# A change to a kernel

A Trainium2 kernel in raw Bass. Each change is traced through the code before it is run; then its result is given, and at the end why.

## The inputs

From the reference program:

~~~python
kernel_name = 'mk_gnn_resnorm_d4_gnn_r32_6e6a53'
~~~

The reference program's inputs, by name, type and shape:

~~~text
x: float32 [3125, 16]
src: int32 [103125]
dst: int32 [103125]
edge_attr_16: float32 [103125, 16]
edge_attr_8: float32 [103125, 8]
edge_type_230: int32 [103125]
edge_type_8: int32 [103125]
node_vec1: float32 [3125, 1]
L1_gnn_W1: float32 [8, 16, 32]
L1_gnn_root1: float32 [16, 32]
L1_gnn_b1: float32 [32]
L1_gnn_W2: float32 [8, 32, 16]
L1_gnn_root2: float32 [32, 16]
L1_gnn_b2: float32 [16]
L2_gnn_rel_weight: float32 [230, 16, 16]
L2_gnn_loop_weight: float32 [16, 16]
L2_gnn_rel_emb: float32 [230, 16]
L3_gnn_W_msg_tp: float32 [16, 8, 16]
L3_gnn_W_msg_lin: float32 [16, 16]
L3_gnn_W_upd_tp: float32 [16, 16, 16]
L3_gnn_W_upd_lin: float32 [16, 16]
~~~

## The kernel

This version passes the check below. Parts that the changes do not touch are left out, as marked.

~~~python
from contextlib import ExitStack
import concourse.bass as bass
from concourse import mybir
F32 = mybir.dt.float32
BF16 = mybir.dt.bfloat16
I32 = mybir.dt.int32
ALU = mybir.AluOpType
ACT = mybir.ActivationFunctionType
AX_X = mybir.AxisListType.X
RMAX = bass.bass_isa.ReduceOp.max
P = 128
N_NODES = 3125
N_EDGES = 103125
NW = -(-N_NODES // P)
T = -(-N_EDGES // P)
G = 13
NG = T // G
assert T % G == 0 and NG % 2 == 0
ON_CHIP = {"l1a": 4}
FEED = 3
MAX_ON = max(ON_CHIP.values())
RUN = 3
RUNS = -(-G // RUN)
D = 16
# ... lines 25 to 27 left out
A8 = 8
BANK = 512
# ... lines 30 to 33 left out
F = D + 1
# ... lines 35 to 49 left out
CH = (TAB + D) // 8
# ... lines 51 to 62 left out
NHALF = 2 * NG
SUB_MAX = 7
# ... lines 65 to 73 left out
def build(nc, x, dst, src, src_flat, dst_flat, first_flat, tile_first, attr16, attr8, rel230, rel8, w1, root1, b1, w2,
          root2, b2, relw, loopw, relemb, wz, lin_diag, upd_diag, ulin_diag, out):
    x_table = nc.dram_tensor("x_table", [P * NW, D], F32, kind="Internal").ap()
    y_table = nc.dram_tensor("y_table", [P * NW * R1, D], F32, kind="Internal").ap()
    t_table = nc.dram_tensor("t_table", [P * NW * R2, D], F32, kind="Internal").ap()
    z_nodes = nc.dram_tensor("z_nodes", [P * NW, D], F32, kind="Internal").ap()
    near_rows = nc.dram_tensor("near_rows", [P, T], BF16, kind="Internal").ap()
    window_rows = nc.dram_tensor("window_rows", [P, T], BF16, kind="Internal").ap()
# ... lines 82 to 84 left out
    with ctx:
        def sb(name, shape, dt=F32):
            return ctx.enter_context(nc.sbuf_tensor(name, shape, dt))
        def sem(name):
            return ctx.enter_context(nc.semaphore(name))
        edge_keys = sb("edge_keys", [P, 6 * T])
        rel_f, rel230_f, dst_key, dst_blk, dst_key0, dst_blk0 = [edge_keys[:, i * T:(i + 1) * T] for i in range(6)]
        first_off0 = sb("first_off0", [P, NG, RUNS], I32)
        select0 = sb("select0", [BN0, P + SHIFT0])
        inv_rel = sb("inv_rel", [P, NW, R1])
        inv_T = sb("inv_T", [NB_HALF, 2, P])
        src_lane = sb("src_lane", [P, T])
        src_win = sb("src_win", [P, T])
        src_row = sb("src_row", [P, T])
        src_blk8 = sb("src_blk8", [P, T])
        first_off_z = sb("first_off_z", [P, NG, RUNS], I32)
        count_c = sb("count_c", [P, BLK8], BF16)
        gather_row = sb("gather_row", [P, T], I32)
        first_off = sb("first_off", [P, NG, RUNS], I32)
        big = sb("big", [P, T * D])
        weights_big = sb("weights_big", [P, TAB + D])
# ... lines 106 to 112 stand in the diff
        sq_e = sb("sq_e", [P, G, D])
        msg = sb("msg", [P, 2, G, D + 1])
        col = {n: sb("e_" + n, [P, G]) for n in ("ss", "ssc", "z", "t", "rz", "u", "a", "q", "f")}
        count = sb("count", [P, 2 * P])
        select = sb("select", [P, R1 + 1, P + SHIFT])
        lane = sb("lane", [P, P])
        part = sb("part", [P, 1])
        ident = sb("ident", [P, P])
        zeros = sb("zeros", [P, BANK])
        flag = sb("flag", [P, 4])
        flag_i = sb("flag_i", [P, 1], I32)
        tick = sb("tick", [P, 1])
        part_i = sb("part_i", [P, 3], I32)
        part_f = sb("part_f", [P, 3 + R1])
        w1_sb = sb("w1_sb", [P, H1])
# ... lines 128 to 149 left out
        acc = ctx.enter_context(nc.psum_tensor("acc", [P, 7 * BANK], F32))
        misc = ctx.enter_context(nc.psum_tensor("misc", [P, BANK], F32))
# ... lines 152 to 168 left out
        attr8_sb = big[:, 0:T * A8].rearrange("p (t d) -> p t d", d=A8)
# ... lines 170 to 172 left out
        late = T * A8
# ... lines 174 to 176 left out
        product = big[:, late + 5200:late + 5200 + SUB_MAX * P]
# ... lines 178 to 183 left out
        tail = [edge_keys[:, s * 2240 + 1792:s * 2240 + 1792 + SUB_MAX * P // 2].bitcast(BF16) for s in range(2)]
# ... lines 185 to 193 left out
        hot_dst = [select[:, :, :].rearrange("p r e -> p (r e)")[:, s * G * P // 2:(s + 1) * G * P // 2].bitcast(BF16)
                   for s in range(2)]
        msg_pre = [rows[:, s, :, :].rearrange("p k d -> p (k d)")[:, 0:SUB_MAX * D] for s in range(2)]
        msg_l3 = [msg[:, s, :, :].rearrange("p k d -> p (k d)")[:, 0:SUB_MAX * D] for s in range(2)]
        hot8 = [hot_small[:, s * SUB_MAX * LO8:(s + 1) * SUB_MAX * LO8] for s in range(2)]
        own = T * A8
# ... lines 200 to 209 left out
        flat_i = hot_flat[:, 0:T].bitcast(I32)
        flat_b = hot_flat[:, T:T + T // 2].bitcast(BF16)
        own_flat = 2 * T
        dst_flat_i = hot_flat[:, own_flat:own_flat + T].bitcast(I32)
        first_flat_i = big[:, 0:T].bitcast(I32)
        near_b = rows[:, :, :, :].rearrange("p s k d -> p (s k d)")[:, 0:T // 2].bitcast(BF16)
        window_b = msg[:, :, :, :].rearrange("p s k d -> p (s k d)")[:, 0:T // 2].bitcast(BF16)
        near_row = [hot_flat[:, s * G * P:s * G * P + G * P // 2].bitcast(BF16) for s in range(2)]
        window_row = [hot_flat[:, s * G * P + G * P // 2:(s + 1) * G * P].bitcast(BF16) for s in range(2)]
        int_a = moving[:, 0, 0:T].bitcast(I32)
        int_b = moving[:, 0, T:2 * T].bitcast(I32)
        int_c = moving[:, 0, 2 * T:3 * T].bitcast(I32)
        int_d = moving[:, 0, 3 * T:4 * T].bitcast(I32)
        int_e = moving[:, 1, 0:T].bitcast(I32)
        int_t = moving[:, 1, T:2 * T].bitcast(I32)
        flt_w = moving[:, 1, 2 * T:3 * T]
        flt_t = moving[:, 1, 3 * T:4 * T]
        flt_u = moving[:, 1, T:2 * T]
        s_edges = sem("edges_loaded")
        s_attr16 = sem("attr16_loaded")
        s_weights = sem("weights_loaded")
        s_attr8 = sem("attr8_loaded")
        s_consts = sem("constants_ready")
        s_iota = sem("iotas_ready")
        s_violation = sem("violation_ready")
        s_allviol = sem("violation_reduced")
        s_flag = sem("flag_ready")
        s_dve = sem("vector_step")
        s_toact = sem("node_operand_ready")
# ... lines 239 to 252 stand in the diff
        s_used = {ph: sem(f"messages_used_{ph}") for ph in PH}
        s_wready = {ph: sem(f"wide_ready_{ph}") for ph in PH}
        s_wused = {ph: sem(f"wide_used_{ph}") for ph in PH}
        s_step = {ph: sem(f"message_step_{ph}") for ph in PH}
        s_summed = sem("sums_complete")
        s_sumread = sem("sums_read")
        s_norm = sem("squared_norms_ready")
        s_tanh = sem("tanh_ready")
        s_stat = sem("table_operand_ready")
        s_tabps = sem("table_product_ready")
        s_ev_a = sem("table_evacuated_by_scalar")
# ... lines 264 to 269 stand in the diff
        s_zrest = sem("z_rest_ready")
        s_zmid = sem("z_mid_ready")
        s_zlow = sem("z_low_ready")
        s_wz = sem("window_one_hot_ready")
        s_wzused = sem("window_one_hot_used")
        s_zg = sem("z_gathered")
        s_prod = sem("z_times_attr_ready")
        s_pre = sem("message_sum_ready")
        s_silu = sem("message_silu_ready")
        s_hot8 = sem("src_low_one_hot_ready")
        s_spread = sem("spread_message_ready")
        s_rest = sem("spread_rest_ready")
        s_tail = sem("spread_tail_ready")
        s_away = sem("src_block_distance_ready")
# ... lines 284 to 305 left out
        def pairs(eng, body, peel=2, tail=0):
            for g in range(peel):
                body(g, g % 2, g // 2)
            with eng.Fori(peel // 2, (NG - tail) // 2) as i:
                body(2 * i, 0, i)
                body(2 * i + 1, 1, i)
            for g in range(NG - tail, NG):
                body(g, g % 2, g // 2)
# ... lines 314 to 320 left out
        def later(g):
            return not isinstance(g, int) or g >= 2
        def not_first(g):
            return not isinstance(g, int) or g >= 1
        def has_next(g, n=1):
            return not isinstance(g, int) or g + n < NG
        def at(g):
            return bass.ds(g * G, G)
        COLUMNS = {"l1a": D, "l1b": D, "l2": F}
# ... lines 330 to 342 left out
        def _(sp):
            for to, frm in ((int_a, dst), (int_b, src), (int_c, rel8), (int_d, rel230),
                            (int_e, tile_first.partition_broadcast(P))):
                sp.dma_start(to, frm).then_inc(s_edges, 16)
# ... lines 347 to 351 left out
            for to, frm in ((w1_sb[:, :], w1), (root1_sb[0:D, :], root1), (root1_sb[D:D + 1, :], b1),
# ... lines 353 to 358 left out
                sp.dma_start(to, frm).then_inc(s_weights, 16)
# ... lines 360 to 362 left out
            sp.dma_start(window_rows, window_b).then_inc(s_lstored, 16)
            sp.wait_ge(s_lanes, 3)
            sp.dma_start(near_rows, near_b).then_inc(s_lstored, 16)
            sp.dma_start(big[:, :], attr16).then_inc(s_attr16, 16)
            sp.wait_ge(s_table, 1)
            sp.dma_start(x_table.rearrange("(p w) d -> p (w d)", p=P),
# ... lines 369 to 379 left out
            def load_lanes(ph):
                n = ON_CHIP[ph]
                flat = lane_rows.rearrange("(o p) t -> o (p t)", o=1).rearrange("o (g e) -> o g e", g=NG)
                def load(g, s, i):
                    if later(g):
                        sp.wait_ge(s_hotT[ph], g - 1)
                    frm = flat[:, bass.ds(g, 1), (G - n) * P:].rearrange("o g e -> o (g e)")
                    sp.dma_start(lane_row[s][:, 0:n * P], frm.partition_broadcast(P)).then_inc(s_lrow[ph][s], 16)
                pairs(sp, load)
            load_lanes("l1a")
            sp.wait_ge(s_table, 2)
            sp.dma_start(y_table.rearrange("(p w) d -> p (w d)", p=P), moving[:, 0, 0:WIDE]).then_inc(s_written, 16)
            t_rows = t_table.rearrange("(p w r) d -> p w (r d)", p=P, w=NW)
            def store(w, s, i):
                sp.wait_ge(s_ev_a, 4 * (w + 1))
                sp.wait_ge(s_ev_v, 4 * (w + 1))
                sp.dma_start(t_rows[:, bass.ds(w, 1), :], stage[s][:, None, :]).then_inc(s_tabst[s], 16)
            windows(sp, store)
            sp.wait_ge(s_tabst[0], 16 * (NW // 2 + 1))
            sp.wait_ge(s_tabst[1], 16 * (NW // 2))
            sp.dma_start(big[:, 0:T * A8], attr8).then_inc(s_attr8, 16)
            sp.wait_ge(s_table, 3)
            sp.dma_start(z_nodes.rearrange("(w p) d -> p w d", p=P), xc[:, :, :]).then_inc(s_written, 16)
# ... lines 403 to 415 stand in the diff
            sp.wait_ge(s_done, 16)
        @block.gpsimd
        def _(pool):
            nc.gpsimd.iota(count[:, :], [[1, 2 * P]], base=0, channel_multiplier=0,
                           allow_small_or_imprecise_dtypes=True)
            nc.gpsimd.iota(lane[:, :], [[1, P]], base=0, channel_multiplier=0, allow_small_or_imprecise_dtypes=True)
            nc.gpsimd.iota(part[:, :], [[0, 1]], base=0, channel_multiplier=1,
                           allow_small_or_imprecise_dtypes=True)
            nc.gpsimd.iota(count_c[:, :], [[1, BLK8]], base=-HALF8, channel_multiplier=0,
# ... lines 425 to 453 stand in the diff
                    pool.wait_ge(s_tabps, 8 * (w - 1))
                nc.gpsimd.tensor_copy(stat[:, s, :], tan_stack_T[:, bass.ds(w, 1), :].rearrange("p o e -> p (o e)")
                                      ).then_inc(s_stat, 1)
            windows(pool, operand)
# ... lines 458 to 470 stand in the diff
                if not isinstance(q, int) or q >= 2:
                    pool.wait_ge(s_used3, q - 1)
                nc.gpsimd.tensor_tensor(rest[h][:, 0:n * P], spread[h][:, 0:n * P], upper(spread[h])[:, 0:n * P],
                                        ALU.subtract).then_inc(s_rest, 1)
# ... lines 475 to 491 stand in the diff
            def function(out_, in_, func, scale=1.0):
                served[0] += 1
                act.wait_ge(s_toact, served[0])
                nc.scalar.activation(out_, in_, func, scale=scale).then_inc(s_fromact, 1)
            function(s_["g"][:, :], s_["f"][:, :], ACT.Sqrt)
            function(s_["d"][:, :], s_["c"][:, :], ACT.Sqrt)
            function(s_["d"][:, :], s_["c"][:, :], ACT.Sqrt)
            function(s_["c"][:, :], s_["b"][:, :], ACT.Sqrt, scale=C)
            function(s_["g"][:, :], s_["f"][:, :], ACT.Ln)
            def evacuate(w, s, i):
                if later(w):
                    act.wait_ge(s_tabst[s], 16 * i)
                for c in (0, 2, 4, 6):
                    act.wait_ge(s_tabps, 8 * w + c + 1)
# ... lines 506 to 514 left out
            pairs(act, hyperbolic)
# ... lines 516 to 523 left out
            def silu(q, h):
                n = (SUB[h][1] - SUB[h][0]) * D
                act.wait_ge(s_pre, q + 1)
                if not isinstance(q, int) or q >= 2:
                    act.wait_ge(s_spread, q - 1)
                nc.scalar.activation(msg_l3[h][:, 0:n], msg_pre[h][:, 0:n], ACT.Silu,
                                     scale=float((D * A8) ** -0.5)).then_inc(s_silu, 1)
            def distance(g):
                if not_first(g):
                    act.wait_ge(s_hoteven, g)
                for k in range(SUB_MAX):
                    last = nc.scalar.activation(away[:, k * BLK8:(k + 1) * BLK8], count_c[:, :], ACT.Abs, scale=-1.0,
                                                bias=src_blk8[:, bass.ds(g * G + k, 1)])
                last.then_inc(s_away, 1)
            def one_hot(g, s):
                act.wait_ge(s_away, g + 1)
                if later(g):
                    act.wait_ge(s_used3, 2 * g - 3)
                nc.scalar.activation(hot_even[s][:, :], away[:, :], ACT.Relu, bias=1.0, scale=-2.0).then_inc(s_hoteven, 1)
            distance(0)
            one_hot(0, 0)
            def last_layer(g, s, i):
                silu(2 * g, 0)
                if has_next(g):
                    distance(g + 1)
                silu(2 * g + 1, 1)
                if has_next(g):
                    one_hot(g + 1, 1 - s)
            pairs(act, last_layer, tail=2)
# ... lines 553 to 556 left out
        def _(dve):
# ... lines 558 to 570 left out
            def layer_norm(v):
                link(V.reduce_sum(s_["a"][:, :], v, AX_X))
# ... lines 573 to 575 left out
                link(V.reduce_sum(s_["b"][:, :], ncx[:, :, :], AX_X))
# ... lines 577 to 585 left out
            V.tensor_scalar(ident[:, :], lane[:, :], part[:, 0:1], None, ALU.is_equal).then_inc(s_topose, 1)
            dve.wait_ge(s_edges, 6 * 16)
            def bits(to, ids, op, n):
                link(V.tensor_scalar(int_t, ids, n, None, op))
                link(V.tensor_copy(to, int_t))
# ... lines 591 to 601 left out
            V.tensor_copy(gather_row[:, :], src_row[:, :]).then_inc(s_index, 1)
# ... lines 603 to 616 left out
            V.reduce_max(flag[:, 0:1], flt_u, AX_X).then_inc(s_violation, 1)
            dve.wait_ge(s_allviol, 1)
            link(V.tensor_scalar(flag[:, 2:3], flag[:, 1:2], 0.0, None, ALU.is_equal))
# ... lines 620 to 622 left out
            def first_columns(to, bank_b, banks, f):
# ... lines 624 to 628 left out
                link(V.tensor_copy(to, flt_t.rearrange("p (g k) -> p g k", k=G)[:, :, 0:G:RUN]))
# ... lines 630 to 647 left out
            link(V.tensor_scalar(select0[:, :], count[0:BN0, 0:P + SHIFT0], part[0:BN0, 0:1], float(SHIFT0),
                                 ALU.subtract, ALU.is_equal))
            V.memset(tick[:, :], 0.0).then_inc(s_flag, 1)
            link(V.tensor_copy(part_i[:, 0:1], part[:, 0:1]))
# ... lines 652 to 655 left out
            link(V.tensor_scalar(part_f[:, 3:3 + R1], count[:, 0:R1], part_f[:, 1:2], None, ALU.is_equal))
            link(V.tensor_scalar(select[:, R1, :], count[:, 0:P + SHIFT], part_f[:, 2:3], None, ALU.is_equal))
# ... lines 658 to 661 left out
            def hot_of(to, n, keys):
                return V.tensor_tensor(to, count[:, None, 0:n].to_broadcast([P, G, n]),
                                       keys[:, :, None].to_broadcast([P, G, n]), ALU.is_equal)
            NORM_STEPS = 11
            def norms(s, g, base):
                v = rows[:, s, :, :]
                n = [0]
                def step(ins):
                    n[0] += 1
                    ins.then_inc(s_step["l2"], 1)
                    dve.wait_ge(s_step["l2"], base + n[0])
                step(V.tensor_tensor(sq_e[:, :, :], v, v, ALU.mult))
                step(V.reduce_sum(col["ss"][:, :], sq_e[:, :, :], AX_X))
# ... lines 675 to 686 left out
            def lanes_hot(ph, g, s, i):
                n = ON_CHIP[ph]
                dve.wait_ge(s_lrow[ph][s], 16 * (i + 1))
                if later(g):
                    dve.wait_ge(s_allw[ph], n * (g - 1))
                V.tensor_scalar(hot_T[s][:, 0:n * P], lane_row[s][:, 0:n * P], part[:, 0:1], None, ALU.is_equal
                                ).then_inc(s_hotT[ph], 1)
                if not_first(g):
                    dve.wait_ge(s_kept[ph], n * g)
                V.tensor_tensor(hot_window[:, 0:n, :], count[:, None, 0:NW].to_broadcast([P, n, NW]),
                                src_win[:, bass.ds(g * G + G - n, n)][:, :, None].to_broadcast([P, n, NW]), ALU.is_equal
                                ).then_inc(s_hotw[ph], 1)
            def keep(ph, g, s, k):
# ... lines 700 to 703 left out
                if not isinstance(g, int) or n * g + k >= 2:
# ... lines 705 to 709 left out
            def own_row(ph, g, s, k):
                n = ON_CHIP[ph]
                dve.wait_ge(s_kept[ph], n * g + k + 1)
                V.reduce_sum(rows[:, s, G - n + k, :], all_windows[(n * s + k) % 2].rearrange("p (w d) -> p d w", d=D),
                             AX_X).then_inc(s_row[ph], 1)
# ... lines 715 to 722 left out
            def near_first():
                blocks = hot_small[:, 0:G * 2].rearrange("p (k b) -> p k b", k=G)
                def group(g, s, i):
                    if not_first(g):
                        dve.wait_ge(s_ready["l0"], g)
                    if later(g):
                        dve.wait_ge(s_used["l0"], g - 1)
                    hot_of(blocks, 2, dst_blk0[:, at(g)])
                    hot_of(rel_hot, R1, rel_f[:, at(g)]).then_inc(s_step["l0"], 1)
                    hot_of(hot_lane[:, s, :, 0:BN0], BN0, dst_key0[:, at(g)])
                    dve.wait_ge(s_step["l0"], g + 1)
                    for c0, c1, val in ((0, D, attr16_sb[:, at(g), :]), (D, F0, rel_hot)):
                        last = V.tensor_tensor(near0(s)[:, :, :, c0:c1],
                                               blocks[:, :, :, None].to_broadcast([P, G, 2, c1 - c0]),
                                               val[:, :, None, :].to_broadcast([P, G, 2, c1 - c0]), ALU.mult)
                    last.then_inc(s_ready["l0"], 1)
                pairs(dve, group)
            def wide_first():
                hot = hot_wide[:, 0:NB0]
                def group(g, s, i):
                    if not_first(g):
                        dve.wait_ge(s_ready["l0"], g)
                    if later(g):
                        dve.wait_ge(s_wused["l0"], G * (g - 1))
                    hot_of(hot_lane[:, s, :, 0:BN0], BN0, dst_key0[:, at(g)])
                    hot_of(rel_hot, R1, rel_f[:, at(g)])
                    for k in range(G):
                        tile = G * g + k
                        one = bass.ds(tile, 1)
                        if k:
                            dve.wait_ge(s_wready["l0"], tile)
                        if not isinstance(g, int) or tile >= 2:
                            dve.wait_ge(s_wused["l0"], tile - 1)
                        mv = wide0((s * G + k) % 2)
                        V.tensor_tensor(hot, count[:, 0:NB0], dst_blk0[:, one].to_broadcast([P, NB0]),
                                        ALU.is_equal).then_inc(s_step["l0"], 1)
                        dve.wait_ge(s_step["l0"], G * g + k + 1)
                        for c0, c1, val in ((0, D, attr16_sb[:, one, :]), (D, F0, rel_hot[:, k:k + 1, :])):
                            last = V.tensor_tensor(mv[:, :, c0:c1], hot[:, :, None].to_broadcast([P, NB0, c1 - c0]),
                                                   val.to_broadcast([P, NB0, c1 - c0]), ALU.mult)
                        last.then_inc(s_wready["l0"], 1)
                    dve.wait_ge(s_wready["l0"], G * (g + 1))
                    V.memset(tick[:, :], 0.0).then_inc(s_ready["l0"], 1)
                pairs(dve, group)
            def near_messages(ph):
                before = NORM_STEPS if ph == "l2" else 0
                on = ON_CHIP.get(ph, 0)
                def group(g, s, i):
                    if not_first(g):
                        dve.wait_ge(s_ready[ph], g)
                    if on and has_next(g):
                        keep(ph, g + 1, 1 - s, 0)
                    if later(g):
                        dve.wait_ge(s_used[ph], g - 1)
                    dve.wait_ge(s_landed[ph][s], 16 * (G - on) * (i + 1))
                    if on:
                        dve.wait_ge(s_row[ph], on * (g + 1))
                    val = rows[:, s, :, :]
                    if ph == "l2":
                        norms(s, g, (before + 1) * g)
                        val = msg[:, s, :, :]
                    mv = near(s)
                    f = val.shape[2]
                    blocks = hot_small[:, 0:G * 2].rearrange("p (k b) -> p k b", k=G)
                    hot_of(blocks, 2, dst_blk[:, at(g)]).then_inc(s_step[ph], 1)
                    dve.wait_ge(s_step[ph], (before + 1) * (g + 1))
                    V.tensor_tensor(mv[:, :, :, 0:f], blocks[:, :, :, None].to_broadcast([P, G, 2, f]),
                                    val[:, :, None, :].to_broadcast([P, G, 2, f]), ALU.mult)
                    hot_of(hot_lane[:, s, :, :], P, dst_key[:, at(g)]).then_inc(s_ready[ph], 1)
                    if on and has_next(g):
                        for k in range(1, on):
                            keep(ph, g + 1, 1 - s, k)
                            own_row(ph, g + 1, 1 - s, k - 1)
                        own_row(ph, g + 1, 1 - s, on - 1)
                        if has_next(g, 2):
                            lanes_hot(ph, g + 2, s, i + 1)
# ... lines 799 to 802 left out
                pairs(dve, group, tail=2 if on else 0)
            def wide_messages(ph):
                before = NORM_STEPS if ph == "l2" else 0
                hot = hot_wide[:, :]
                on = ON_CHIP.get(ph, 0)
                def group(g, s, i):
                    if not_first(g):
                        dve.wait_ge(s_ready[ph], g)
                    if later(g):
                        dve.wait_ge(s_wused[ph], G * (g - 1))
                    if on:
                        own_rows(ph, g, s)
                        if has_next(g):
                            lanes_hot(ph, g + 1, 1 - s, i + s)
                        dve.wait_ge(s_row[ph], on * (g + 1))
                    dve.wait_ge(s_landed[ph][s], 16 * (G - on) * (i + 1))
                    if ph == "l2":
                        norms(s, g, (before + G) * g)
                    hot_of(hot_lane[:, s, :, :], P, dst_key[:, at(g)])
                    for k in range(G):
                        tile = G * g + k
                        one = bass.ds(tile, 1)
                        val = msg[:, s, k:k + 1, :] if ph == "l2" else rows[:, s, k:k + 1, :]
                        f = val.shape[2]
                        if k:
                            dve.wait_ge(s_wready[ph], tile)
                        if not isinstance(g, int) or tile >= 2:
                            dve.wait_ge(s_wused[ph], tile - 1)
                        mv = wide((s * G + k) % 2)
                        V.tensor_tensor(hot, count[:, 0:NB], dst_blk[:, one].to_broadcast([P, NB]),
                                        ALU.is_equal).then_inc(s_step[ph], 1)
                        dve.wait_ge(s_step[ph], (before + G) * g + before + k + 1)
                        V.tensor_tensor(mv[:, :, 0:f], hot[:, :, None].to_broadcast([P, NB, f]),
                                        val.to_broadcast([P, NB, f]), ALU.mult).then_inc(s_wready[ph], 1)
                    dve.wait_ge(s_wready[ph], G * (g + 1))
                    V.memset(tick[:, :], 0.0).then_inc(s_ready[ph], 1)
                if on:
                    lanes_hot(ph, 0, 0, 0)
                pairs(dve, group, tail=2 if on else 0)
# ... lines 842 to 876 left out
            link(V.reduce_sum(deg[:, :], counts, AX_X))
# ... lines 878 to 899 left out
            messages("l1a")
            V.scalar_tensor_tensor(gather_row[:, :], src_row[:, :], float(R1), rel_f[:, :], ALU.mult, ALU.add
# ... lines 902 to 918 left out
            messages("l1b")
            V.scalar_tensor_tensor(gather_row[:, :], src_row[:, :], float(R2), rel230_f[:, :], ALU.mult, ALU.add
# ... lines 921 to 927 left out
            link(V.reduce_sum(s_["a"][:, :], na[:, :, :], AX_X))
# ... lines 929 to 954 left out
            def evacuate(w, s, i):
                if later(w):
# ... lines 957 to 961 left out
                V.tensor_copy(loopv[:, bass.ds(w, 1), :].rearrange("p o d -> p (o d)"), misc[:, LAST_TAB:CH])
# ... lines 963 to 966 left out
            link(V.reduce_sum(s_["a"][:, :], na[:, :, :], AX_X))
# ... lines 968 to 973 left out
            def rest_of_network(near_path):
                near_messages("l2") if near_path else wide_messages("l2")
# ... lines 976 to 982 left out
                link(V.reduce_sum(s_["a"][:, :], na[:, :, :], AX_X))
# ... lines 984 to 988 left out
                link(V.reduce_sum(s_["a"][:, :], na[:, :, :], AX_X))
                link(V.tensor_tensor(na[:, :, :], loopv[:, :, :], loopv[:, :, :], ALU.mult))
                link(V.reduce_sum(s_["b"][:, :], na[:, :, :], AX_X))
                link(V.tensor_tensor(na[:, :, :], loopv[:, :, :], nb[:, :, :], ALU.mult))
                link(V.reduce_sum(s_["c"][:, :], na[:, :, :], AX_X))
# ... lines 994 to 1005 left out
                layer_norm(nb[:, :, :])
                V.memset(tick[:, :], 0.0).then_inc(s_table, 1)
                dve.wait_ge(s_table, 3)
                to_tensor(V.memset(tick[:, :], 0.0))
                V.tensor_copy(nodeT[0:D, :, :].rearrange("p w e -> p (w e)"), acc[0:D, 0:NW * P]).then_inc(s_topose, 1)
                dve.wait_ge(s_attr8, 16)
                for r, (u0, u1) in enumerate(((0, ZROUND), (ZROUND, ZWIN))):
                    dve.wait_ge(s_zhigh, r + 1)
                    V.tensor_tensor(z_rest[:, u0 * P:u1 * P], acc[:, 0:(u1 - u0) * P], z_part[0][:, u0 * P:u1 * P],
                                    ALU.subtract).then_inc(s_zrest, 1)
                    dve.wait_ge(s_zmid, r + 1)
                    V.tensor_tensor(z_part[2][:, u0 * P:u1 * P], z_rest[:, u0 * P:u1 * P], z_part[1][:, u0 * P:u1 * P],
                                    ALU.subtract).then_inc(s_zlow, 1)
                dve.wait_ge(s_zlow, 2)
# ... lines 1020 to 1026 stand in the diff
                        V.scalar_tensor_tensor(hot_wz[w % 2][:, 0:(k1 - k0) * P], window_row[s][:, k0 * P:k1 * P], float(w),
                                               hot_dst[s][:, k0 * P:k1 * P], ALU.is_equal, ALU.mult).then_inc(s_wz, 1)
                def spread_out(q, h):
                    n = SUB[h][1] - SUB[h][0]
                    dve.wait_ge(s_hot8, q + 1)
                    dve.wait_ge(s_silu, q + 1)
                    if not isinstance(q, int) or q >= 2:
                        dve.wait_ge(s_used3, q - 1)
                    V.tensor_tensor(spread[h][:, 0:n * P].rearrange("p (k l d) -> p k l d", l=LO8, d=D),
                                    hot8[h][:, 0:n * LO8].rearrange("p (k l) -> p k l", l=LO8)[:, :, :, None
                                                                                               ].to_broadcast([P, n, LO8, D]),
# ... lines 1038 to 1043 stand in the diff
                    tiles = bass.ds(g * G + k0, n)
                    if not near_path:
                        window_hots(q, g, h, s, i)
                    if not isinstance(q, int) or q >= 1:
                        dve.wait_ge(s_pre, q)
                    dve.wait_ge(s_zg, q + 1)
                    V.tensor_tensor(product[:, 0:n * P].rearrange("p (k h j) -> p k h j", h=D, j=A8),
                                    zg_ps[h][:, 0:n * P].rearrange("p (k h j) -> p k h j", h=D, j=A8),
                                    attr8_sb[:, tiles, :][:, :, None, :].to_broadcast([P, n, D, A8]), ALU.mult
                                    ).then_inc(s_prod, 1)
                    if not isinstance(q, int) or q >= 2:
                        dve.wait_ge(s_spread, q - 1)
# ... lines 1056 to 1061 stand in the diff
                        for k in range(n):
# ... lines 1063 to 1078 stand in the diff
                link(V.tensor_scalar(agg_b, acc[0:PB, BANK:BANK + NBT * LD], lin, None, ALU.mult))
                link(V.tensor_copy(x_bT, acc[:, 2 * BANK:2 * BANK + NBT * PB]))
                for bt in range(NBT):
                    to_tensor(V.memset(tick[:, :], 0.0))
                    link(V.tensor_tensor(y_prod.rearrange("p (l k h) -> p l k h", l=LO8, k=D),
                                         y_ps.rearrange("p (l k h) -> p l k h", l=LO8, k=D),
                                         agg_b[:, bt * LD:(bt + 1) * LD].rearrange("p (l h) -> p l h", l=LO8)[:, :, None, :
                                                                        ].to_broadcast([PB, LO8, D, D]), ALU.mult))
                    link(V.reduce_sum(v_b[:, bt * LD:(bt + 1) * LD], y_prod.rearrange("p (c h) -> p c h", h=D), AX_X))
                to_act(V.memset(tick[:, :], 0.0))
                to_tensor(V.memset(tick[:, :], 0.0))
                to_tensor(V.tensor_copy(u_bT, acc[:, 0:NBT * PB]))
                link(V.tensor_scalar(agg_b, acc[0:PB, BANK:BANK + NBT * LD], lin, None, ALU.mult))
                x_flat = x_b[:, :, :].rearrange("p b c -> p (b c)")
                link(V.scalar_tensor_tensor(agg_b, x_flat, 2.0, agg_b, ALU.mult, ALU.add))
# ... lines 1094 to 1097 left out
                link(V.reduce_sum(col_b[0], by_node(agg_b), AX_X))
# ... lines 1099 to 1101 left out
                link(V.reduce_sum(col_b[1], by_node(u_b), AX_X))
# ... lines 1103 to 1112 left out
        def _(pe):
# ... lines 1114 to 1122 left out
            def add(to, lanes, mv):
                return M.matmul(to, lanes, mv, start=False, stop=False, skip_group_check=True)
# ... lines 1125 to 1127 left out
            def on_chip(ph, g, s, k):
# ... lines 1129 to 1131 left out
                if not isinstance(g, int) or n * g + k >= 1:
# ... lines 1133 to 1137 left out
            def scatter_first():
                def near_group(g, s, i):
                    loads[0] += 1
                    first = [pe.alloc_register(f"first_column_{loads[0]}_{k}") for k in range(RUNS)]
                    pe.load(first, first_off0[0:1, bass.ds(g, 1), :])
                    cols = [pe.snap(r, donate=True, min_val=0, max_val=BANKS_B0 * BANK - 2 * F0) for r in first]
                    pe.wait_ge(s_ready["l0"], g + 1)
                    for k in range(G):
                        last = add(acc[0:BN0, bass.ds(cols[k // RUN], 2 * F0)], hot_lane[:, s, k, 0:BN0],
# ... lines 1147 to 1157 left out
                with pe.If(narrow):
                    pairs(pe, near_group)
                with pe.Else():
                    pairs(pe, wide_group)
                close()
            def scatter(ph, near_path=None):
                f = COLUMNS[ph]
                on = ON_CHIP.get(ph, 0)
                def near_group(g, s, rows_of=None):
                    loads[0] += 1
                    first = [pe.alloc_register(f"first_column_{loads[0]}_{k}") for k in range(RUNS)]
                    pe.load(first, first_off[0:1, bass.ds(g, 1), :])
                    cols = [pe.snap(r, donate=True, min_val=0, max_val=7 * BANK - 2 * F) for r in first]
                    pe.wait_ge(s_ready[ph], g + 1)
                    for k in range(G):
                        to = acc[:, bass.ds(cols[k // RUN], 2 * F)].rearrange("p (b f) -> p b f", f=F)
                        last = add(to[:, :, 0:f], hot_lane[:, s, k, :], near(s)[:, k, :, 0:f])
# ... lines 1175 to 1177 left out
                def near_step(g, s, i):
                    if not on:
                        near_group(g, s)
                    elif isinstance(g, int) and g == 0:
                        for k in range(on):
                            on_chip(ph, 1, 1, k)
                    elif has_next(g):
# ... lines 1185 to 1189 left out
                def wide_group(g, s, i):
                    for k in range(on):
                        on_chip(ph, g, s, k)
                    for k in range(G):
                        pe.wait_ge(s_wready[ph], G * g + k + 1)
                        mv = wide((s * G + k) % 2)
                        for b in range(BANKS_B):
                            n = min(BANK_B, NB - b * BANK_B)
                            to = acc_bank[:, b, 0:n * F].rearrange("p (b f) -> p b f", f=F)
                            last = add(to[:, :, 0:f], hot_lane[:, s, k, :], mv[:, b * BANK_B:b * BANK_B + n, 0:f])
                        last.then_inc(s_wused[ph], 1)
                clear(BANKS_B)
                if near_path is not None:
                    pairs(pe, near_step if near_path else wide_group)
                    close()
                    return
                with pe.If(narrow):
                    for k in range(on):
                        on_chip(ph, 0, 0, k)
                    pairs(pe, near_step, tail=2 if on else 0)
                with pe.Else():
                    pairs(pe, wide_group)
                close()
            def to_nodes(to, of, r):
                for b in range(BW):
                    last = M.matmul(to, select[:, r, SHIFT - BN * b:SHIFT - BN * b + P],
                                    of[:, b:NB:BW, :], start=(b == 0), stop=(b == BW - 1))
# ... lines 1217 to 1226 left out
            for to, c0, c1 in ((misc[:, 0:NW * D], 0, D), (counts_ps, D, F0)):
                for b in range(BW0):
                    last = M.matmul(to, select0[:, SHIFT0 - BN0 * b:SHIFT0 - BN0 * b + P],
# ... lines 1230 to 1233 left out
            scatter("l1a")
# ... lines 1235 to 1261 left out
            scatter("l1b")
# ... lines 1263 to 1267 left out
            def table(w, s, i):
                pe.wait_ge(s_stat, w + 1)
                for c in range(8):
                    if not_first(w):
# ... lines 1272 to 1275 left out
                    to = misc[:, 0:CH] if c == 7 else acc[:, c * BANK:c * BANK + CH]
                    M.matmul(to, stat[:, s, :], w_high_mid[:, c * CH:(c + 1) * CH], start=True, stop=False)
                    M.matmul(to, stat[0:KX, s, :], w_low[:, c * CH:(c + 1) * CH], start=False, stop=True
                             ).then_inc(s_tabps, 1)
            windows(pe, table)
            pe.wait_ge(s_sumread, 2)
            def rest_of_network(near_path):
                scatter("l2", near_path)
# ... lines 1284 to 1300 left out
                def first_windows(g):
                    loads[0] += 1
                    first = [pe.alloc_register(f"first_column_{loads[0]}_{k}") for k in range(RUNS)]
                    pe.load(first, first_off_z[0:1, bass.ds(g, 1), :])
                    return [pe.snap(r, donate=True, min_val=0, max_val=(ZWIN - 1) * P) for r in first]
                def near_z(q, g, h, s, cols):
                    k0, k1 = SUB[h]
                    if h == 0:
                        pe.wait_ge(s_hotdst, g + 1)
                    if not_first(g):
                        pe.wait_ge(s_prod, q - 1)
                    for k in range(k0, k1):
                        for i in range(3):
                            last = M.matmul(zg_ps[h][:, (k - k0) * P:(k - k0 + 1) * P], hot_dst[s][:, k * P:(k + 1) * P],
                                            z_part[i][:, bass.ds(cols[k // RUN], P)], start=(i == 0), stop=(i == 2))
                    last.then_inc(s_zg, 1)
                def wide_z(q, g, h):
                    k0, k1 = SUB[h]
                    if not_first(g):
                        pe.wait_ge(s_prod, q - 1)
# ... lines 1321 to 1330 left out
                    M.matmul(tick_ps, zeros[:, 0:P], zeros[:, 0:1], start=True, stop=True).then_inc(s_zg, 1)
                def add_by_src(q, h, s, i):
# ... lines 1333 to 1336 left out
                    for k in range(k1 - k0):
                        for part_of in (upper(spread[h]), upper(rest[h]), tail[h]):
                            last = add(acc_src, part_of[:, k * P:(k + 1) * P], hot[:, k * BLK8:(k + 1) * BLK8])
                    last.then_inc(s_used3, 1)
                def last_layer(g, s, i):
                    cols = first_windows(g) if near_path else None
                    for h in range(2):
                        near_z(2 * g + h, g, h, s, cols) if near_path else wide_z(2 * g + h, g, h)
                        if not_first(g):
                            add_by_src(2 * g + h - 2, h, 1 - s, g - 1)
                pairs(pe, last_layer)
                add_by_src(NHALF - 2, 0, 1, NG - 1)
                add_by_src(NHALF - 1, 1, 1, NG - 1)
# ... lines 1350 to 1379 left out
def kernel(x, src, dst, edge_attr_16, edge_attr_8, edge_type_230, edge_type_8, node_vec1, L1_gnn_W1, L1_gnn_root1,
# ... lines 1381 to 1397 left out
    run_first = np.repeat(dst_e[0].reshape(NG, G)[:, ::RUN], RUN, axis=1)[:, :G].reshape(1, T)
# ... lines 1399 to 1433 left out
~~~

## The check

Each version is built for the chip and then run in the instruction-level simulator with its race detector on. The run must end, and the outputs must be finite and agree with the reference within bounds. A version can fail by a data race, a semaphore race, a deadlock, NaN or inf, wrong values, a read of memory that it has not written, or a refusal by the build. The simulator fills memory that was never written with NaN and refuses most reads of bytes that still belong to an earlier tile. The race detector takes semaphore waits and drains, with what follows from them, as order. Queue order serves between TensorE's matmuls and transposes, except in the row-tile case below; on another engine it does not order a compute instruction's write after an earlier compute instruction's read, whatever the distance. It also counts as data races, when nothing orders them, two engines on one PSUM bank and 32-partition quadrant, reads included; two matmuls from different row tiles of one tiling mode into one bank and quadrant; and two Pool instructions in which different Q7 cores both read or both write the same 16 partitions, the cores being counted from each operand's start partition. A wait on an engine's compute instruction covers its earlier compute instructions. Most reads of SBUF or PSUM bytes last written under another tensor's name are refused, padding included.

## Change 1, to the kernel above

~~~diff
--- before.py
+++ after.py
@@ -106,7 +106,6 @@
         moving = sb("moving", [P, 2, MOVE])
         hot_lane = sb("hot_lane", [P, 2, G, P])
         rows = sb("rows", [P, 2, G, D])
-        row_index = sb("row_index", [P, 2, G], I32)
         hot_small = sb("hot_small", [P, G * NW])
         hot_wide = sb("hot_wide", [P, NB])
         hot_window = sb("hot_window", [P, MAX_ON, NW])
@@ -239,14 +238,12 @@
         s_fromact = sem("node_function_ready")
         s_topose = sem("node_operand_for_tensor")
         s_posed = sem("node_product_ready")
-        s_seen = sem("row_index_seen")
         s_tangent = sem("tangent_transposed")
         s_wsplit = sem("weight_parts_ready")
         s_wstack = sem("weight_parts_stacked")
         s_table = sem("table_source_ready")
         s_written = sem("table_written")
         s_index = sem("gather_rows_ready")
-        s_staged = sem("row_index_staged")
         s_landed = {ph: [sem(f"rows_landed_{ph}_{s}") for s in range(2)] for ph in ("l1a", "l1b", "l2", "l3")}
         PH = ("l0", "l1a", "l1b", "l2", "l3")
         s_ready = {ph: sem(f"messages_ready_{ph}") for ph in PH}
@@ -264,6 +261,7 @@
         s_ev_v = sem("table_evacuated_by_vector")
         s_tabst = [sem(f"table_stored_{s}") for s in range(2)]
         s_nrow = [sem(f"dst_rows_loaded_{s}") for s in range(2)]
+        s_wrow = [sem(f"window_rows_loaded_{s}") for s in range(2)]
         s_hotdst = sem("dst_one_hot_ready")
         s_zps = sem("z_product_ready")
         s_zhigh = sem("z_high_ready")
@@ -403,13 +401,17 @@
             sp.wait_ge(s_written, 48)
             sp.dma_start(x_b[:, :, :], z_nodes.rearrange("(b p l) d -> p b (l d)", p=PB, l=LO8)).then_inc(s_xb, 16)
             sp.dma_start(upd_sb, upd_diag).then_inc(s_xb, 16)
+            near_of, window_of = [of.rearrange("(o p) t -> o (p t)", o=1).rearrange("o (g e) -> o g e", g=NG)
+                                  for of in (near_rows, window_rows)]
+            def group_of(of, g):
+                return of[:, bass.ds(g, 1), :].rearrange("o g e -> o (g e)").partition_broadcast(P)
             def load_rows(g, s, i):
                 if later(g):
+                    sp.wait_ge(s_hotdst, g - 1)
+                sp.dma_start(near_row[s], group_of(near_of, g)).then_inc(s_nrow[s], 16)
+                if later(g):
                     sp.wait_ge(s_zg, 2 * g - 2)
-                for to, of in ((near_row, near_rows), (window_row, window_rows)):
-                    frm = of.rearrange("(o p) t -> o (p t)", o=1).rearrange("o (g e) -> o g e", g=NG)
-                    frm = frm[:, bass.ds(g, 1), :].rearrange("o g e -> o (g e)")
-                    sp.dma_start(to[s], frm.partition_broadcast(P)).then_inc(s_nrow[s], 16)
+                sp.dma_start(window_row[s], group_of(window_of, g)).then_inc(s_wrow[s], 16)
             pairs(sp, load_rows)
             sp.wait_ge(s_out, 1)
             sp.dma_start(out, out_b).then_inc(s_done, 16)
@@ -425,29 +427,27 @@
                            allow_small_or_imprecise_dtypes=True).then_inc(s_iota, 1)
             pool.wait_ge(s_violation, 1)
             nc.gpsimd.partition_all_reduce(flag[:, 1:2], flag[:, 0:1], P, RMAX).then_inc(s_allviol, 1)
-            def gather(n, ph, table):
+            def gather(ph, table):
                 tiles = G - ON_CHIP.get(ph, 0)
-                def group(g, s, i):
-                    if later(g):
+                for g in range(NG):
+                    s, i = g % 2, g // 2
+                    if g >= 2:
                         pool.wait_ge(s_ready[ph], g - 1)
                         pool.wait_ge(s_landed[ph][s], 16 * tiles * i)
-                    nc.gpsimd.tensor_copy(row_index[:, s, :], gather_row[:, at(g)]).then_inc(s_staged, 1)
-                    pool.wait_ge(s_staged, n * NG + g + 1)
-                    pool.sem_inc(s_seen, 1)
                     for k in range(tiles):
+                        t = g * G + k
                         nc.gpsimd.indirect_dma_start(
                             out=rows[:, s, k, :], out_offset=None, in_=table,
-                            in_offset=bass.IndirectOffsetOnAxis(ap=row_index[:, s, k:k + 1], axis=0),
+                            in_offset=bass.IndirectOffsetOnAxis(ap=gather_row[:, t:t + 1], axis=0),
                         ).then_inc(s_landed[ph][s], 16)
-                pairs(pool, group)
                 pool.wait_ge(s_landed[ph][0], 16 * tiles * NG // 2)
                 pool.wait_ge(s_landed[ph][1], 16 * tiles * NG // 2)
             pool.wait_ge(s_index, 1)
             pool.wait_ge(s_written, 16)
-            gather(0, "l1a", x_table)
+            gather("l1a", x_table)
             pool.wait_ge(s_index, 2)
             pool.wait_ge(s_written, 32)
-            gather(1, "l1b", y_table)
+            gather("l1b", y_table)
             pool.wait_ge(s_tangent, 1)
             def operand(w, s, i):
                 if later(w):
@@ -458,13 +458,8 @@
             pool.wait_ge(s_index, 3)
             pool.wait_ge(s_tabst[0], 16 * (NW // 2 + 1))
             pool.wait_ge(s_tabst[1], 16 * (NW // 2))
-            gather(2, "l2", t_table)
+            gather("l2", t_table)
             pool.wait_ge(s_table, 3)
-            def one_hot(g, s, i):
-                pool.wait_ge(s_nrow[s], 32 * (i + 1))
-                if later(g):
-                    pool.wait_ge(s_zg, 2 * g - 2)
-                nc.gpsimd.tensor_scalar(hot_dst[s], near_row[s], part[:, 0:1], None, ALU.is_equal).then_inc(s_hotdst, 1)
             def split(q, h):
                 n = SUB[h][1] - SUB[h][0]
                 pool.wait_ge(s_spread, q + 1)
@@ -475,17 +470,9 @@
                 pool.wait_ge(s_rest, q + 1)
                 nc.gpsimd.tensor_tensor(tail[h][:, 0:n * P], rest[h][:, 0:n * P], upper(rest[h])[:, 0:n * P],
                                         ALU.subtract).then_inc(s_tail, 1)
-            def last_layer(g, s, i):
-                if not_first(g):
-                    split(2 * g - 1, 1)
-                if isinstance(g, int) and g == 0:
-                    one_hot(0, 0, 0)
-                if has_next(g):
-                    one_hot(g + 1, 1 - s, i + s)
+            for g in range(NG):
                 split(2 * g, 0)
-            for g in range(NG):
-                last_layer(g, g % 2, g // 2)
-            split(NHALF - 1, 1)
+                split(2 * g + 1, 1)
         @block.scalar
         def _(act):
             served = [0]
@@ -1020,7 +1007,7 @@
                 def window_hots(q, g, h, s, i):
                     k0, k1 = SUB[h]
                     dve.wait_ge(s_hotdst, g + 1)
-                    dve.wait_ge(s_nrow[s], 32 * (i + 1))
+                    dve.wait_ge(s_wrow[s], 16 * (i + 1))
                     for w in range(NW):
                         if not isinstance(q, int) or NW * q + w >= 2:
                             dve.wait_ge(s_wzused, NW * q + w - 1)
@@ -1038,6 +1025,9 @@
                                     msg_l3[h][:, 0:n * D].rearrange("p (k d) -> p k d", d=D)[:, :, None, :
                                                                                              ].to_broadcast([P, n, LO8, D]),
                                     ALU.mult).then_inc(s_spread, 1)
+                def dst_hots(g, s, i):
+                    dve.wait_ge(s_nrow[s], 16 * (i + 1))
+                    V.tensor_scalar(hot_dst[s], near_row[s], part[:, 0:1], None, ALU.is_equal).then_inc(s_hotdst, 1)
                 def half(q, g, h, s, i):
                     k0, k1 = SUB[h]
                     n = k1 - k0
@@ -1056,6 +1046,11 @@
                     V.tensor_tensor(hot8[h][:, 0:n * LO8].rearrange("p (k l) -> p k l", l=LO8),
                                     count[:, None, 0:LO8].to_broadcast([P, n, LO8]),
                                     src_lane[:, tiles][:, :, None].to_broadcast([P, n, LO8]), ALU.is_equal).then_inc(s_hot8, 1)
+                    dve.wait_ge(s_prod, q + 1)
+                    V.reduce_sum(msg_pre[h][:, 0:n * D], product[:, 0:n * P].rearrange("p (c j) -> p c j", j=A8), AX_X
+                                 ).then_inc(s_pre, 1)
+                    if h == 0 and has_next(g):
+                        dst_hots(g + 1, 1 - s, i + s)
                     if h == 1:
                         if later(g):
                             dve.wait_ge(s_used3, 2 * g - 2)
@@ -1063,16 +1058,12 @@
                             last = V.tensor_scalar(hot_odd[s][:, k * BLK8:(k + 1) * BLK8], count_c[:, :],
                                                    src_blk8[:, bass.ds(g * G + k0 + k, 1)], None, ALU.is_equal)
                         last.then_inc(s_hotodd, 1)
-                    dve.wait_ge(s_prod, q + 1)
-                    V.reduce_sum(msg_pre[h][:, 0:n * D], product[:, 0:n * P].rearrange("p (c j) -> p c j", j=A8), AX_X
-                                 ).then_inc(s_pre, 1)
-                    if not isinstance(q, int) or q >= 1:
-                        spread_out(q - 1, 1 - h)
+                    spread_out(q, h)
                 def last_layer(g, s, i):
                     half(2 * g, g, 0, s, i)
                     half(2 * g + 1, g, 1, s, i)
-                pairs(dve, last_layer)
-                spread_out(NHALF - 1, 1)
+                dst_hots(0, 0, 0)
+                pairs(dve, last_layer, tail=2)
                 dve.wait_ge(s_summed, 5)
                 lin = float(D ** -0.5)
                 to_tensor(V.tensor_copy(sums_s, acc_src))
~~~

### Trace

**Step 1. The hunks in order.**
- Allocations: `row_index` goes (2*13*4 = 104 bytes per partition). Semaphores `s_seen` and `s_staged` go, and `s_wrow[0..1]` arrives.
- SP `load_rows`: `near_row[s]` is loaded after `s_hotdst >= g-1`, on `s_nrow[s]`. `window_row[s]` is loaded after `s_zg >= 2g-2`, on `s_wrow[s]`.
- Pool `gather`: fully unrolled, offsets read straight from `gather_row`, staging removed.
- Pool last layer: `one_hot` is gone and only `split` remains.
- DVE `window_hots`: waits `s_wrow[s] >= 16*(i+1)` in place of `s_nrow >= 32*(i+1)`.
- DVE `dst_hots`: new writer of `hot_dst[s]`.
- DVE `half`: `reduce_sum` moves up, `dst_hots(g+1)` follows in h=0, and `spread_out(q, h)` is no longer one half late.
- DVE loop: `tail=2`, with `dst_hots(0, 0, 0)` in front.

**Step 2. Removed names.** Does any printed line still wait on `s_seen` or `s_staged`? The only users were `pool.sem_inc(s_seen, 1)` and the two staging lines, all removed. Space shrinks.

**Step 3. Gather.** T = 806, G = 13, NG = 62. For "l1a", tiles = 9, so group 0 reads columns 0..8, group 2 reads 26..34, group 61 reads 793..801. All are below 806. The offset operand is `[P,1]` I32, as `row_index[:, s, k:k+1]` was, and the table and DMA count are unchanged. Can DVE rewrite `gather_row` while a gather still reads it? DVE's rewrite stands after `messages("l1a")`, where each group waits `s_landed[ph][s] >= 16*(G-on)*(i+1)`: 144 for groups 0 and 1, and 16*9*31 = 4464 for groups 60 and 61. Full counts mean that every gather has landed and consumed its offsets. The next read waits `s_index >= 2`, incremented by the rewrite itself. `rows[s]` reuse at g >= 2 waits `s_ready >= g-1` and the full landed count. Closed by those waits.

**Step 4. `hot_dst` on DVE.** Group 0 is made before the loop, group 1 in half(0), group 2 in half(2), group 61 in half(120). Slots and counts: s=0 gives `(2i+1, slot 1, i)` and s=1 gives `(2i+2, slot 0, i+1)`, which match `s_nrow` at 16*(index+1). The Fori covers g = 2..59, so its unconditional `has_next` reaches only group 60. Groups 60 and 61 are Python ints, and 61 skips.
Is an old reader of slot 1-s still running? Writing group g+1 overwrites g-1, whose near matmuls are q = 2g-2 and 2g-1, complete at `s_zg >= 2g`. Half(2g) has already passed `dve.wait_ge(s_zg, q + 1)`, that is 2g+1. PE reads the new one after `s_hotdst >= g+2`. The operands are bf16 in, an fp32 `[P,1]` scalar and bf16 out, in SBUF, which VectorE accepts. The first write lands in `select`'s bytes after `s_table >= 3` and `s_zlow >= 2`; PE's z work behind `s_zlow` follows its `to_nodes` products, as far as the printed lines show.

**Step 5. Deadlock around the earlier `spread_out`.** At q = 2g it needs `s_hot8 >= q+1` (just issued), `s_silu >= q+1` (ACT needs `s_pre >= q+1`, now issued before) and `s_used3 >= 2g-1`. The last is `add_by_src(2g-2)`, which PE runs right after `near_z(2g)`; that has finished, since `s_zg >= 2g+1` was seen. Its tail comes from Pool's `split(2g-2)`, whose spread was done one group ago.
At q = 2g+1, `s_used3 >= 2g` is `add_by_src(2g-1)`, queued after `near_z(2g+1)`, which needs only `s_prod >= 2g`. Its `hot_odd` for group g-1 was made in half(2g-1). `hot_odd` for g waits `s_used3 >= 2g-2`, already available. ACT `one_hot(g+1)` waits 2g-1, likewise. No cycle appears. Lines 1333 to 1336 are left out.

**Step 6. Buffers of the half.** `msg_pre[h]` at q overwrites what silu(q-2) read, and `spread_out(q-2)` waited `s_silu >= q-1`. `product` waits `s_pre >= q`. `hot8[h]` waits `s_spread >= q-1`. `msg_l3[h]` is rewritten by ACT after `s_spread >= q-1`. `spread[h]` waits `s_used3 >= q-1`, which follows Pool's tail. Each pair has its wait.

**Step 7. `near_row` loads.** Load g (g >= 2) overwrites g-2 in the same slot. `s_hotdst >= g-1` means dst_hots(g-2) finished, and it had waited 16*(i+1) on `s_nrow[s]`. Thus load 2 follows both the landing and the reading of load 0, and load 61 follows those of load 59. No later `s_nrow` increment can meet an earlier wait.

**Step 8. `window_row` loads.** The removed Pool line `pool.wait_ge(s_nrow[s], 32 * (i + 1))` ran in both paths and covered both DMAs of a slot. Who now waits for a window load to land? Only `dve.wait_ge(s_wrow[s], 16 * (i + 1))` in `window_hots`, called under `if not near_path:`. On the near path nobody waits on `s_wrow`.
Load 0 and load 2 both write `window_row[0]`. Before load 2 SP waits `s_hotdst >= 1` and `s_zg >= 2`. `s_hotdst >= 1` rests on `s_nrow[0] >= 16`, the landing of near load 0, issued before window load 0. `s_zg >= 2` is near_z(0) and near_z(1), which use `hot_dst[0]`, `z_part` and `first_off_z`; none reads `window_row`. For g = 30 the same holds with window load 28, and for g = 61 with load 59. Could same-queue issue order serve? The Trainium skill, DMA: Bandwidth & Descriptors, says that a later descriptor may finish while an earlier one has not finished writing, and that only the full completion semaphore orders two DMAs. Two DMA writes of the same bytes are therefore unordered.

**Step 9. Does the near path run?** It depends on the violation flag, computed from the inputs, and the drawn inputs are not printed. Per-run first columns (`run_first`, from `dst_e`) and about 33 edges per node suggest edges ordered by destination, the case the near path serves. On the wide path, window_hots(g-2) waits for the landing and feeds the wide product behind `s_zg`, so SP's wait would close the pair.

**Step 10. Weighing.** Steps 3 to 7 close. The fault found is the write-after-write between `window_row[s]` loads g-2 and g on the near path. The bytes are unused there, so values would stay right and nothing would hang. The forecast is a data race reported at the third window load. The remaining doubt is which path the inputs select and whether same-queue DMA writes are reported.

Verdict before the run: it fails with a data race (chance of passing: 33 in 100).

### Result

The version failed with a data race.

~~~text
RaceCondition: Single-core race (core 0)
WRITE(hot_lane) without proper synchronization with prior op WRITE(hot_lane) that updates window_rows_loaded_0 to 16, but this WRITE only waited on window_rows_loaded_0 >= 0. Both are SDMA packets (numbered per (queue, engine) ring, over the whole run, in the order their producers registered them): prior is packets on HWDGE queue of SP (qSPDynamicHW) engines 0,1,2,3,4,5,6,7,8,9,10,11,12,13,14,15 (#130 on engine 0); current is packets on HWDGE queue of SP (qSPDynamicHW) engines 0,1,2,3,4,5,6,7,8,9,10,11,12,13,14,15 (#134 on engine 0): same ring (engine 0), but no packet from #130 up to (not inc [cut]
Prior Instruction I-180 :  SP DMACopy out=[dt.bfloat16@hot_lane_set+1664:[[6656, 128], [1, 1664]]] in=[dt.bfloat16@window_rows_set:[[0, 128], [1, 1664]]] queue=qSPDynamicHW mode=Copy oob_is_err=True cce_op=AluOpType.bypass single_packet=False ant_dge_precooked=True  update:S[window_rows_loaded_0]+=16
Current Instruction I-203 :  SP DMACopy wait:S[z_gathered]>=R[SP_tmp_200] out=[dt.bfloat16@hot_lane_set+1664:[[6656, 128], [1, 1664]], R64[SP_bcreg0_lo:SP_bcreg0_hi]] in=[dt.bfloat16@window_rows_set:R[SP_tmp_195][[0, 128], [1, 1664]], R64[SP_bcreg0_lo:SP_bcreg0_hi]] queue=qSPDynamicHW mode=Copy oob_is_err=True cce_op=AluOpType.bypass single_packet=False ant_dge_precooked=True  update:S[window_rows_loaded_0]+=16
~~~

## Trying a fix

Step 8 found this: I-180 is window load 0, I-203 the loop's load into `window_row[0]`, holding only `z_gathered`. SP needs `s_wrow[s] >= 16 * i`; step 8's missing near-path waiter also leaves loads 60 and 61 unawaited, hence two final DVE waits for 16*31 = 496.

~~~diff
--- before.py
+++ after.py
@@ -412,4 +412,5 @@
                 if later(g):
                     sp.wait_ge(s_zg, 2 * g - 2)
+                    sp.wait_ge(s_wrow[s], 16 * i)
                 sp.dma_start(window_row[s], group_of(window_of, g)).then_inc(s_wrow[s], 16)
             pairs(sp, load_rows)
@@ -1065,4 +1066,6 @@
                 dst_hots(0, 0, 0)
                 pairs(dve, last_layer, tail=2)
+                dve.wait_ge(s_wrow[0], 16 * (NG // 2))
+                dve.wait_ge(s_wrow[1], 16 * (NG // 2))
                 dve.wait_ge(s_summed, 5)
                 lin = float(D ** -0.5)
~~~

Before load g its slot has exactly i earlier loads, so 16*i demands every one landed and counts no later increment. The final 496 per slot is reachable: load 61 needs only `s_hotdst >= 60`, `s_zg >= 120` and load 59. No bytes are added and no wait closes a cycle. The remaining risk is a second fault in the last layer, hidden because the run stopped at the third window load, perhaps in left-out lines. Chance of passing: 84 in 100.

The patched version passed the check.

The run confirms that the added waits clear the report, and it showed no further fault; the patched version was not run on a chip. The patch cures the fault. SP's wait alone closes the reported pair, and gives up the overlap of two loads into one slot. The two final DVE waits were not tested alone: they restore a landing wait on the near path, and on the wide path `window_hots` already supplies it.

## Why change 1 failed

The deciding rule is in the Trainium skill's DMA page: within one ring a later write is not ordered after an earlier write, nothing is ordered across engines, and only the full completion count shows that a load has landed. Before the change, Pool's `pool.wait_ge(s_nrow[s], 32 * (i + 1))` covered both row loads of a slot on both paths, and `s_hotdst`, then `s_zg`, carried that back to SP.

On a chip no wait rules out the overlap, but no printed near-path line reads `window_row`, and the wide path waits. The reported pair would likely change no output (not run); later users of these bytes in left-out lines are unseen.

The trace in hindsight. Step 8 decided it, by asking who waits for a window load on each path, and it holds. The counts recounted here hold: 806 columns, 4464, groups 2 to 59 in the Fori, third window load. Step 3 (the `s_index` increment on the rewrite of `gather_row`), step 4 (work behind `s_zlow`) and step 5 (lines 1333 to 1336) rested partly on left-out lines; step 9 inferred the near path from edge order. The failing run settles that same-queue DMA writes are reported, and makes the near path likely, since the wide path would have ordered the pair. The patched version passed, so no fault was left for this check to report.

To carry over. When one load semaphore is split in two and its common waiter is removed, check on each branch that some wait still covers each DMA's landing before its slot is loaded again, even where that branch never reads the data.
